# A change to a kernel

A Trainium2 kernel in raw Bass. Each change is traced through the code before it is run; then its result is given, and at the end why.

## The inputs

From the reference program:

~~~python
kernel_name = 'mk_recurrent_d1_jaxref_r4_d7a39b'
~~~

The reference program's inputs, by name, type and shape:

~~~text
L0_attn_hidden_states: float32 [4, 1024, 512]
L0_attn_w_qkvz: float32 [6144, 512]
L0_attn_w_ba: float32 [32, 512]
L0_attn_conv_w: float32 [4096, 4]
L0_attn_dt_bias: float32 [16]
L0_attn_A_log: float32 [16]
L0_attn_norm_weight: float32 [128]
L0_attn_w_out: float32 [512, 2048]
L0_ffn_w_router: float32 [512]
L0_ffn_b_router: float32 []
L0_ffn_norm1_w: float32 [512]
L0_ffn_wv: float32 [512, 512]
L0_ffn_bv: float32 [512]
L0_ffn_wo: float32 [512, 512]
L0_ffn_norm2_w: float32 [512]
L0_ffn_w_gate: float32 [512, 1408]
L0_ffn_w_up: float32 [512, 1408]
L0_ffn_w_down: float32 [1408, 512]
~~~

## The kernel

This version passes the check below. Parts that the changes do not touch are left out, as marked.

~~~python
from contextlib import ExitStack
import numpy as np
import concourse.bass as bass
from concourse import mybir
ALU = mybir.AluOpType
ACT = mybir.ActivationFunctionType
F32 = mybir.dt.float32
F16 = mybir.dt.float16
P = 128
BATCH, T, D = 4, 1024, 512
KT = D // P
FF = 1408
FT = FF // P
NUM_K, NUM_V, TAPS = 8, 16, 4
REP = NUM_V // NUM_K
GROUPS = 2
GK, GV = NUM_K // GROUPS, NUM_V // GROUPS
ROWS_K = 2 * P + 2 * REP * P
GROWS = GK * ROWS_K
HALO = TAPS - 1
PADT = T + HALO
TILE = 256
# ... lines 23 to 29 stand in the diff
BODY_TILES = T // TILE
BODY_CHUNKS = BODY_TILES * CPT
UNITS = BODY_CHUNKS * NB
LEVELS = 7
HALVES = 2
HALF = HEADS // HALVES
PIPE = 3
# ... lines 37 to 39 left out
RMS_EPS = 1e-6
L2_EPS = 1e-6
SCALE = float(P) ** -0.5
C_ID, C_GT, C_ONE, C_LE = range(4)
# ... lines 44 to 46 left out
def constants():
    r = np.arange(P)
    c, m = np.zeros((P, N_CONST, P), np.float32), np.zeros((P, N_MASK, P), np.float16)
    c[:, C_ID] = m[:, M_ID] = np.eye(P)
# ... lines 51 to 53 left out
    c[:, C_ONE] = 1.0
    for i in range(KPB):
        m[:, M_LT + i] = SCALED * (r[:, None] < r[None, :])
        m[:, M_LE + i] = r[:, None] <= r[None, :]
    for lv in range(LEVELS):
        s = 1 << lv
        a, b = r[:, None] // s, r[None, :] // s
        off = (a // 2 == b // 2) & (a % 2 == 1) & (b % 2 == 0)
# ... lines 62 to 150 stand in the diff
            for j in range(NJ):
                dve.wait_ge(s["stat"], NJ * u + j + 1)
                dve.bn_aggr(mv[:, j, :], stats[:, j, :]).then_inc(s["mvs"], 1)
# ... lines 154 to 282 stand in the diff
                i = pe.matmul(bank[2 + f % 2][:], wg_sb[:, k, f * P:(f + 1) * P], h2t[:, u % 2, k, :], start=(k == 0), stop=(k == KT - 1))
            i.then_inc(s["g_ps"], 1)
            if n >= 2:
                pe.wait_ge(s["hid_sb"], n - 1 if f >= 2 else FT * u)
            for k in range(KT):
                i = pe.matmul(bank[4 + f % 2][:], wu_sb[:, k, f * P:(f + 1) * P], h2t[:, u % 2, k, :], start=(k == 0), stop=(k == KT - 1))
            i.then_inc(s["u_ps"], 1)
        def act_gate(act, u, f):
            n = FT * u + f
            act.wait_ge(s["g_ps"], n + 1)
            if f >= 2:
# ... lines 294 to 301 stand in the diff
            dve.wait_ge(s["u_ps"], n + 1)
            dve.wait_ge(s["g_act"], n + 1)
            if u and f == 0:
# ... lines 305 to 441 stand in the diff
    while len(order) < sum(map(len, streams)):
        could = []
        for i, stream in enumerate(streams):
            if at[i] < len(stream):
                after = needs(stream[at[i]])
                if all(a in end for a in after):
                    engine = length(stream[at[i]])[0][0]
                    could.append((max([free.get(engine, 0.0), behind[i]] + [end[a] for a in after]), i))
        first = min(could)[0]
        when, i = min((c for c in could if c[0] <= first + slack), key=lambda c: c[1])
        step = streams[i][at[i]]
# ... lines 453 to 458 left out
        at[i] += 1
        order.append(step)
    return order
def merged(*lists):
    at = [((i + 0.5) / len(steps), n, step) for n, steps in enumerate(lists) for i, step in enumerate(steps)]
    return [step for _, _, step in sorted(at, key=lambda x: x[:2])]
def attention(nc, bank, x, cst, masks, w_qkvz, w_ba, conv_w, dt_bias, a_log, norm_weight, w_out, xt_d, g_d, part_d, out):
    with ExitStack() as ctx:
        def sb(name, shape, dtype=F32):
            return ctx.enter_context(nc.sbuf_tensor(name, shape, dtype))
        def sem(name):
            return ctx.enter_context(nc.semaphore(name))
        con, mask = sb("con", [P, N_CONST, P]), sb("mask", [P, N_MASK, P], F16)
        ident, le, gt, ones = (con[:, i, :] for i in (C_ID, C_LE, C_GT, C_ONE))
# ... lines 473 to 478 left out
        mhalf = sb("mhalf2", [P, 16])
# ... lines 480 to 509 left out
        c_in, c_set = sem("c_in"), sem("c_set")
# ... lines 511 to 521 left out
        s = {n: sem("a_" + n) for n in names}
        first, last = s[names[0]].num, s[names[-1]].num
        def next_round():
            nc.gpsimd.sem_clear(range(first, last + 1))
            nc.all_engine_barrier()
        with nc.Block() as block:
            @block.sync
            def _(sp):
                sp.dma_start(con[:], cst).then_inc(c_in, 16)
                sp.dma_start(mask[:], masks).then_inc(c_in, 16)
                sp.dma_start(nw[:], norm_weight.rearrange("(p a) -> p a", a=1)).then_inc(c_in, 16)
                sp.wait_ge(c_in, 48)
            @block.vector
            def _(dve):
                dve.memset(mhalf[:], -0.5).then_inc(c_set, 1)
                dve.wait_ge(c_set, 1)
        def load_weights(g):
# ... lines 539 to 542 left out
            with nc.Block() as block:
                @block.sync
                def _(sp):
                    for n, (kind, r) in enumerate(loads):
                        if n >= 2:
                            sp.wait_ge(s["wtr_ps"], last_of[n - 2] + 1)
                        if kind == "in":
                            sp.dma_start(stage[n % 2].rearrange("p (a d) -> p a d", a=2), w_qkvz[bass.ds(g * GROWS + r * 2 * P, 2 * P), :].rearrange("(a p) d -> p a d", p=P)).then_inc(s[f"wrow{n % 2}_in"], 16)
                        elif kind == "out":
                            sp.dma_start(stage[n % 2], w_out[r * P:(r + 1) * P, bass.ds(g * (GV * P), GV * P)]).then_inc(s[f"wrow{n % 2}_in"], 16)
                        else:
                            sp.dma_start(stage[n % 2][0:4 * GK, 0:D], w_ba[bass.ds(g * (4 * GK), 4 * GK), :]).then_inc(s[f"wrow{n % 2}_in"], 16)
                    spans = [(0, GK, NUM_K * P, GK * P), (GK, 2 * GK, 0, GK * P), (2 * GK, 4 * GK, 2 * NUM_K * P, GV * P)]
                    for lo, hi, base, width in spans:
                        sp.dma_start(taps[:, lo:hi, :], conv_w[bass.ds(g * width + base, width), :].rearrange("(h p) t -> p h t", p=P)).then_inc(s["small_in"], 16)
                    sp.dma_start(dtb[:], dt_bias[bass.ds(g * GV, GV)].partition_broadcast(P)).then_inc(s["small_in"], 16)
                    sp.dma_start(neg_a[:], a_log[bass.ds(g * GV, GV)].partition_broadcast(P)).then_inc(s["small_in"], 16)
                    sp.wait_ge(s["small_in"], 80)
                @block.tensor
                def _(pe):
                    for i, (n, kind, r, part) in enumerate(steps):
                        pe.wait_ge(s[f"wrow{n % 2}_in"], 16 * (n // 2 + 1))
                        if i >= 2:
                            pe.wait_ge(s["wtr_sb"], i - 1)
                        rows = 4 * GK if kind == "ba" else P
                        for k in range(4):
                            c = (part * 4 + k) * P
                            t = pe.transpose(bank[i % 2][:, k * P:k * P + rows], stage[n % 2][0:rows, c:c + P], ident[0:rows, 0:rows])
                        t.then_inc(s["wtr_ps"], 1)
                @block.vector
                def _(dve):
                    for i, (n, kind, r, part) in enumerate(steps):
                        dve.wait_ge(s["wtr_ps"], i + 1)
                        src = bank[i % 2][:].rearrange("p (k c) -> p k c", k=4)
                        if kind == "in":
                            dve.tensor_copy(wt[:, :, (2 * r + part) * P:(2 * r + part + 1) * P], src).then_inc(s["wtr_sb"], 1)
                        elif kind == "out":
                            dve.tensor_copy(wot[:, part * 4:part * 4 + 4, r * P:(r + 1) * P], src).then_inc(s["wtr_sb"], 1)
                        else:
                            dve.tensor_copy(wba[:], src[:, :, 0:4 * GK]).then_inc(s["wtr_sb"], 1)
                    dve.wait_ge(s["nega"], 1)
                    dve.tensor_scalar(neg_a[:], neg_a[:], -1.0, None, ALU.mult).then_inc(s["nega"], 1)
                @block.scalar
                def _(act):
                    act.wait_ge(s["small_in"], 80)
                    act.activation(neg_a[:], neg_a[:], ACT.Exp).then_inc(s["nega"], 1)
# ... lines 589 to 612 left out
        fills = [step for step in tile_steps if step[0] in ("sums", "keys", "keys back", "values") or step[0] == "product" and step[2] == 0]
# ... lines 614 to 634 left out
        def pe_product(pe, q, par, i, k):
            kind, h = prods[i]
            n = q * NP + i
            if k == 0:
                if i == 0:
                    pe.wait_ge(s[f"x_in{par}"], 16 * (q // 2 + 1))
# ... lines 641 to 654 left out
        def act_product(act, q, par, i):
# ... lines 656 to 658 left out
            if kind in "kqv":
# ... lines 660 to 662 left out
                act.activation(raw[:, f % 2, :], b_p[:, 0:WIN], ACT.Copy).then_inc(s["pj_sb"], 1)
# ... lines 664 to 668 left out
            else:
                act.activation(ba[:, h].rearrange("p k s r -> p (k s r)"), b_p[:, 0:4 * GK], ACT.Copy).then_inc(s["pj_sb"], 1)
        def dve_conv(dve, q, par, i, tap):
            kind, h = feats[i]
            n = q * NF + i
            acc, src = feature(par, kind, h), raw[:, i % 2, tap:tap + TILE]
# ... lines 675 to 699 left out
            pool.tensor_tensor(sq[:], a, a, ALU.mult).then_inc(s["sq_sb"], 1)
# ... lines 701 to 708 left out
            b_tr = tile_bank("sums", j)
# ... lines 710 to 860 left out
        def act_gate(act, c):
            act.wait_ge(s["gc_ps"], c + 1)
            if c >= 2:
                act.wait_ge(s["s_sb"], NB * (c - 1))
                act.wait_ge(s["gs_sb"], 3 * (c - 1))
            act.activation(gex[:, c % 2].rearrange("p a h -> p (a h)"), b_a[:, 0:3 * GV], ACT.Exp).then_inc(s["gc_sb"], 1)
# ... lines 867 to 973 left out
        def each_head(pe, dst, lhsT, rhs, done=None, start=True, stop=True):
# ... lines 975 to 1069 left out
                dve.wait_ge(s["v_sb"], tile * UPT)
# ... lines 1071 to 1141 left out
        def act_squares(act, n):
            act.wait_ge(s["xf_sb"], n + 1)
            if n:
                act.wait_ge(s["rm1_sb"], n)
                act.wait_ge(s["sn_sb"], n)
            for h in range(HEADS):
                i = act.activation(osq[:, h], tq[:, n % 2, h], ACT.Square, accum_out=ssq[:, h:h + 1])
            i.then_inc(s["sn_sb"], 1)
        def pool_rms(pool, n):
            pool.wait_ge(s["sn_sb"], n + 1)
            if n:
                pool.wait_ge(s["xn_sb"], n)
            pool.tensor_scalar(rms[:], ssq[:], 1.0 / P, RMS_EPS, ALU.mult, ALU.add).then_inc(s["rm1_sb"], 1)
            pool.wait_ge(s["rm1_sb"], n + 1)
            pool.tensor_tensor(rms[:], rms[:], mhalf[:, 0:HEADS], ALU.pow).then_inc(s["rm_sb"], 1)
            pool.wait_ge(s["rm_sb"], n + 1)
            pool.tensor_tensor(tq[:, n % 2], tq[:, n % 2], rms[:].unsqueeze(2).broadcast_to([P, HEADS, P]), ALU.mult).then_inc(s["xn_sb"], 1)
# ... lines 1159 to 1289 left out
        order = scheduled([*streams["halves"], streams["tiles"], streams["build"], streams["core"], streams["out"]], length, needs,
                          loose=("tile", "out", "kend", "recall", "query", "eps", "learn", "answer"))
        with nc.Fori(0, GROUPS) as g:
            load_weights(g)
            with nc.Block() as block:
                @block.sync
                def _(sp):
                    load_tile(sp, 0, 0, 0)
                @block.tensor
                def _(pe):
                    for step in tile_steps:
                        pe_tile(pe, 0, 0, step)
                @block.scalar
                def _(act):
                    for step in tile_steps:
                        act_tile(act, 0, 0, step)
                @block.vector
                def _(dve):
                    for step in tile_steps:
                        dve_tile(dve, 0, 0, step)
                @block.gpsimd
                def _(pool):
                    for step in tile_steps:
                        pool_tile(pool, 0, 0, step)
            next_round()
            with nc.Fori(0, BATCH) as b:
                row = b * T
                with nc.Block() as block:
                    @block.sync
                    def _(sp):
                        def load(q):
                            load_tile(sp, q, (q + 1) % 2, b * PADT + ((q + 1) * TILE if q + 1 < BODY_TILES else PADT))
                        load(0)
                        load(1)
                        for c in range(BODY_CHUNKS):
# ... lines 1325 to 1328 left out
                            for dst, src in ((prow, part_d), (grow, g_d), (xrow, x)):
                                sp.dma_start(dst[:], src[bass.ds(row + c * P, P), :]).then_inc(s["rows_in"], 16)
# ... lines 1331 to 1337 left out
                    def _(pe):
# ... lines 1339 to 1374 left out
                    def _(act):
# ... lines 1376 to 1401 left out
                    def _(dve):
# ... lines 1403 to 1427 left out
                    @block.gpsimd
                    def _(pool):
                        for kind, *i in order:
# ... lines 1431 to 1437 left out
                                pool_kend(pool, *i)
                            elif kind == "gated":
                                pool_gate_out(pool, *i)
                            elif kind == "norm":
                                pool_rms(pool, *i)
                            elif kind == "out":
                                if i[1] == GV - 1:
# ... lines 1445 to 1457 stand in the diff
def kernel(**inputs):
    import concourse.bacc as bacc
    from concourse.bass_utils import run_bass_kernel_spmd
    nc = bacc.Bacc("TRN2", target_bir_lowering=False, num_devices=1)
    arrays, args = {}, []
    def give(name, a):
        a = np.ascontiguousarray(a)
        arrays[name] = a
        args.append(nc.dram_tensor(name, a.shape, mybir.dt.from_np(a.dtype), kind="ExternalInput").ap())
    give("x", np.asarray(inputs["L0_attn_hidden_states"]).reshape(BATCH * T, D))
    for name, a in zip(("cst", "masks"), constants()):
        give(name, a)
    for name in _INS:
        give(name, np.asarray(inputs["L0_attn_" + name]))
    for name in _FFN:
        a = np.asarray(inputs["L0_ffn_" + name])
        if name == "b_router":
# ... lines 1475 to 1480 stand in the diff
    r = run_bass_kernel_spmd(nc, [arrays], core_ids=[0])
    return r.results[0]["out"].reshape(BATCH, T, D)
~~~

## The check

Each version is built for the chip and then run in the instruction-level simulator with its race detector on. The run must end, and the outputs must be finite and agree with the reference within bounds. A version can fail by a data race, a semaphore race, a deadlock, NaN or inf, wrong values, a read of memory that it has not written, or a refusal by the build. The simulator fills memory that was never written with NaN and refuses most reads of bytes that still belong to an earlier tile. The race detector takes semaphore waits and drains, with what follows from them, as order. Queue order serves between TensorE's matmuls and transposes, except in the row-tile case below; on another engine it does not order a compute instruction's write after an earlier compute instruction's read, whatever the distance. It also counts as data races, when nothing orders them, two engines on one PSUM bank and 32-partition quadrant, reads included; two matmuls from different row tiles of one tiling mode into one bank and quadrant; and two Pool instructions in which different Q7 cores both read or both write the same 16 partitions, the cores being counted from each operand's start partition. A wait on an engine's compute instruction covers its earlier compute instructions. Most reads of SBUF or PSUM bytes last written under another tensor's name are refused, padding included.

## Change 1, to the kernel above

~~~diff
--- before.py
+++ after.py
@@ -23,7 +23,7 @@
 CPT = TILE // P
 WIN = TILE + HALO
 FTILE = 512
-RUN_TILES = 4
+UNITS_F = BATCH * T // FTILE
 HEADS = 4
 KPB = HEADS // REP
 NB = GV // HEADS
@@ -62,89 +62,101 @@
         m[:, M_L + lv] = (np.eye(P) - off) / SCALED
     m[:, M_L0T] = m[:, M_L].T
     return c, m
-def feed_forward(nc, bank, x, cst, w_router, b_router, norm1_w, wv, bv, wo, norm2_w, w_gate, w_up, w_down, xt_d, g_d, part_d):
+def feed_forward(nc, bank, x, cst, w_router, b_router, norm1_w, wvt, bv, wo, norm2_w, w_gate, w_up, w_down, xt_d, g_d, part_d):
     with ExitStack() as ctx:
         def sb(name, shape, dtype=F32):
             return ctx.enter_context(nc.sbuf_tensor(name, shape, dtype))
         def sem(name):
             return ctx.enter_context(nc.semaphore(name))
         NJ = FTILE // P
-        BUFS = 3
-        ident = sb("f_ident", [P, P])
-        ones = sb("f_ones", [P, P])
-        wv_sb, wo_sb = sb("wv_sb", [P, KT, D]), sb("wo_sb", [P, KT, D])
+        ident, zero = sb("f_ident", [P, P]), sb("f_zero", [P, D])
+        wvt_sb, wo_sb, bvb = sb("wvt_sb", [P, KT, D]), sb("wo_sb", [P, KT, D]), sb("bvb", [P, KT, P])
+        wvo, cbias = sb("wvo", [P, KT, D]), sb("cbias", [P, D])
         wg_sb, wu_sb = sb("wg_sb", [P, KT, FF]), sb("wu_sb", [P, KT, FF])
         wd_sb = sb("wd_sb", [P, FT, D])
         wr_sb, br_sb = sb("wr_sb", [P, D]), sb("br_sb", [P, 1])
         n1_sb, n2_sb, bv_sb = sb("n1_sb", [P, KT]), sb("n2_sb", [P, KT]), sb("bv_sb", [P, KT])
-        eps_sb, mhalf = sb("eps_sb", [P, 1]), sb("mhalf", [P, NJ])
-        xn = sb("xn", [P, BUFS, NJ, D])
-        junk, junk2 = sb("junk", [P, D], F16), sb("junk2", [P, D], F16)
+        mhalf = sb("mhalf", [P, NJ])
+        xn, h = sb("xn", [P, 2, NJ, D]), sb("h", [P, 2, NJ, D])
+        junk, junk2, junk3 = (sb(n, [P, D], F16) for n in ("junk", "junk2", "junk3"))
         stats, mv = sb("stats", [P, NJ, 6]), sb("mv", [P, NJ, 2])
         rstd, ssq, r1 = sb("rstd", [P, NJ]), sb("ssq", [P, NJ]), sb("r1", [P, NJ])
-        score, routed, kept = sb("score", [P, NJ]), sb("routed", [P, BUFS, NJ]), sb("kept", [P, BUFS, NJ])
-        h1 = sb("h1", [P, 2, D])
-        xt, h1t = sb("xt", [P, KT, FTILE]), sb("h1t", [P, KT, FTILE])
-        vt = sb("vt", [P, KT, FTILE])
-        hsq = vt
-        ht, h2t = sb("ht", [P, 2, KT, FTILE]), sb("h2t", [P, 2, KT, FTILE])
-        r2, r2diag = sb("r2", [P, NJ]), sb("r2diag", [P, NJ, P])
+        score, routed, kept = sb("score", [P, NJ]), sb("routed", [P, 3, NJ]), sb("kept", [P, 3, NJ])
+        xt = sb("xt", [P, 2, KT, FTILE])
+        ssh, r2 = sb("ssh", [P, NJ]), sb("r2", [P, NJ])
+        h2 = sb("h2", [P, 2, D])
+        h2t = sb("h2t", [P, 2, KT, FTILE])
         gate = sb("gate", [P, 2, FTILE])
-        zero = gate[:, 0]
         hid = sb("hid", [P, FT, FTILE])
         sel = sb("sel", [P, 2, D])
-        w_in, w_late, z_set, z_out = (sem(n) for n in ("w_in", "w_late", "z_set", "z_out"))
-        names = ["x_in", "stat", "mvs", "var", "rst", "xnd", "sqd", "scr", "r1a", "r1d", "rtd", "kpt", "h1d", "trx", "trh", "xtd", "h1td",
-                 "xt_out", "v_ps", "v_sb", "a_ps", "h_sb", "sq_sb", "ss_ps", "ms_sb", "r2_sb", "r2diag", "r2_ps", "h2_sb", "g_ps", "u_ps", "g_act",
-                 "hid_sb", "d_ps", "xk", "selw", "g_done", "g_out0", "g_out1"]
+        names = ["c_in", "r_in", "w_in", "g_in", "d_in", "z_set", "z_out", "h_set", "bvb", "wvo_ps", "wvo_sb", "cb_ps", "cb_sb",
+                 "x_in0", "x_in1", "x_in2", "x_in3", "stat", "mvs", "var", "rst", "xnd", "sqd", "scr", "r1a", "r1d", "rtd", "kpt", "xc",
+                 "trx", "xtd", "xt_out", "a_ps", "h_sb", "sq_sb", "r2a", "r2d", "h2s", "trh", "h2td", "xk", "hk",
+                 "g_ps", "u_ps", "g_act", "hid_sb", "d_ps", "selw", "g_done", "g_out0", "g_out1"]
         s = {n: sem("f_" + n) for n in names}
         first, last = s[names[0]].num, s[names[-1]].num
         kp = lambda a: a.rearrange("(k p) n -> p k n", p=P)
         tail = xt_d.shape[2] - BATCH * PADT
         zeros = [(xt_d[:, :, b * PADT:b * PADT + HALO], zero[:, 0:KT * HALO].rearrange("p (k c) -> p k c", k=KT)) for b in range(BATCH)]
         zeros += [(xt_d[:, k, BATCH * PADT:], zero[:, 0:tail]) for k in range(KT)]
-        zeros += [(part_d.rearrange("(r p) d -> p r d", p=P), zero.unsqueeze(1).broadcast_to([P, BATCH * T // P, D]))]
-        late = [(wg_sb[:], kp(w_gate)), (wu_sb[:], kp(w_up)), (wd_sb[:], kp(w_down))]
-        early = [(ident[:], cst[:, C_ID, :]), (ones[:], cst[:, C_ONE, :]), (wv_sb[:], kp(wv)), (wo_sb[:], kp(wo)),
-                 (wr_sb[:], w_router.partition_broadcast(P)), (br_sb[:], b_router.partition_broadcast(P)),
-                 (n1_sb[:], norm1_w), (n2_sb[:], norm2_w), (bv_sb[:], bv)]
-        with nc.Block() as block:
-            @block.sync
-            def _(sp):
-                for dst, src in early:
-                    sp.dma_start(dst, src).then_inc(w_in, 16)
-                sp.wait_ge(w_in, 16 * len(early))
-            @block.scalar
-            def _(act):
-                act.wait_ge(w_in, 16 * len(early))
-                for dst, src in late:
-                    act.dma_start(dst, src).then_inc(w_late, 16)
-                act.wait_ge(z_set, 1)
-                for dst, src in zeros:
-                    act.dma_start(dst, src).then_inc(z_out, 16)
-            @block.gpsimd
-            def _(pool):
-                pool.memset(zero, 0.0).then_inc(z_set, 1)
-                pool.memset(eps_sb[:], RMS_EPS)
-                pool.memset(mhalf[:], -0.5)
+        zeros += [(part_d.rearrange("(r p) d -> p r d", p=P), zero[:].unsqueeze(1).broadcast_to([P, BATCH * T // P, D]))]
+        small = [(n1_sb[:], norm1_w), (n2_sb[:], norm2_w), (bv_sb[:], bv)]
+        route = [(wr_sb[:], w_router.partition_broadcast(P)), (br_sb[:], b_router.partition_broadcast(P))]
+        def pe_merge_weights(pe):
+            pe.wait_ge(s["w_in"], 32)
+            for k in range(KT):
+                for e in range(KT):
+                    i = pe.matmul(bank[2 + k][:], wvt_sb[:, e, k * P:(k + 1) * P], wo_sb[:, e, :], start=(e == 0), stop=(e == KT - 1))
+                i.then_inc(s["wvo_ps"], 1)
+            pe.wait_ge(s["bvb"], 1)
+            for e in range(KT):
+                i = pe.matmul(bank[6][:], bvb[:, e, :], wo_sb[:, e, :], start=(e == 0), stop=(e == KT - 1))
+            i.then_inc(s["cb_ps"], 1)
+        def act_merge_weights(act):
+            act.wait_ge(s["c_in"], 16 * (1 + len(small)))
+            for k in range(KT):
+                act.wait_ge(s["wvo_ps"], k + 1)
+                act.activation(wvo[:, k, :], bank[2 + k][:], ACT.Identity, scale=n1_sb[:, k:k + 1]).then_inc(s["wvo_sb"], 1)
+        def dve_spread_bias(dve):
+            dve.wait_ge(s["c_in"], 16 * (1 + len(small)))
+            dve.tensor_copy(bvb[:], bv_sb[:].unsqueeze(2).broadcast_to([P, KT, P])).then_inc(s["bvb"], 1)
+        def dve_bias(dve):
+            dve.wait_ge(s["cb_ps"], 1)
+            dve.tensor_copy(cbias[:], bank[6][:]).then_inc(s["cb_sb"], 1)
         def pool_layernorm(pool, u):
             pool.wait_ge(s["mvs"], NJ * (u + 1))
+            if u:
+                pool.wait_ge(s["xnd"], NJ * u)
             pool.tensor_scalar(rstd[:], mv[:, :, 1], LN_EPS, None, ALU.add).then_inc(s["var"], 1)
             pool.wait_ge(s["var"], u + 1)
             pool.tensor_tensor(rstd[:], rstd[:], mhalf[:], ALU.pow).then_inc(s["rst"], 1)
             pool.wait_ge(s["sqd"], NJ * (u + 1))
             if u:
-                pool.wait_ge(s["h1d"], NJ * u)
+                pool.wait_ge(s["h_sb"], NJ * u)
             pool.tensor_scalar(r1[:], ssq[:], 1.0 / D, RMS_EPS, ALU.mult, ALU.add).then_inc(s["r1a"], 1)
             pool.wait_ge(s["r1a"], u + 1)
             pool.tensor_tensor(r1[:], r1[:], mhalf[:], ALU.pow).then_inc(s["r1d"], 1)
-        def pool_rms(pool, u):
-            pool.wait_ge(s["ms_sb"], u + 1)
-            pool.tensor_tensor(r2[:], r2[:], mhalf[:], ALU.pow).then_inc(s["r2_sb"], 1)
+        def pool_offset(pool, u, j):
+            pool.wait_ge(s["xnd"], NJ * u + j + 1)
+            if u == 0 and j == 0:
+                pool.wait_ge(s["cb_sb"], 1)
+            if u >= 2:
+                pool.wait_ge(s["selw"], NJ * (u - 2) + j + 1)
+            pool.tensor_tensor(h[:, u % 2, j, :], xn[:, u % 2, j, :], cbias[:], ALU.add).then_inc(s["xc"], 1)
+        def pool_rms(pool, u, j):
+            n = NJ * u + j
+            pool.wait_ge(s["sq_sb"], n + 1)
+            if u:
+                pool.wait_ge(s["h2s"], n - NJ + 1)
+            pool.tensor_scalar(r2[:, j:j + 1], ssh[:, j:j + 1], 1.0 / D, RMS_EPS, ALU.mult, ALU.add).then_inc(s["r2a"], 1)
+            pool.wait_ge(s["r2a"], n + 1)
+            pool.tensor_tensor(r2[:, j:j + 1], r2[:, j:j + 1], mhalf[:, 0:1], ALU.pow).then_inc(s["r2d"], 1)
         def dve_stats(dve, u):
-            dve.wait_ge(s["x_in"], 16 * (u + 1))
             for j in range(NJ):
-                dve.bn_stats(stats[:, j, :], xn[:, u % BUFS, j, :]).then_inc(s["stat"], 1)
+                dve.wait_ge(s[f"x_in{j}"], 16 * (u + 1))
+                if u:
+                    dve.wait_ge(s["mvs"], NJ * (u - 1) + j + 1)
+                dve.bn_stats(stats[:, j, :], xn[:, u % 2, j, :]).then_inc(s["stat"], 1)
             if u:
                 dve.wait_ge(s["xnd"], NJ * u)
                 dve.wait_ge(s["var"], u)
@@ -154,129 +166,109 @@
         def dve_normalise(dve, u):
             dve.wait_ge(s["rst"], u + 1)
             for j in range(NJ):
-                rows = xn[:, u % BUFS, j, :]
+                rows = xn[:, u % 2, j, :]
                 dve.tensor_scalar(rows, rows, mv[:, j, 0:1], rstd[:, j:j + 1], ALU.subtract, ALU.mult).then_inc(s["xnd"], 1)
         def dve_router(dve, u):
+            if u == 0:
+                dve.wait_ge(s["r_in"], 16 * len(route))
             for j in range(NJ):
-                n, rows = NJ * u + j, xn[:, u % BUFS, j, :]
+                n, rows = NJ * u + j, xn[:, u % 2, j, :]
                 dve.wait_ge(s["xnd"], n + 1)
                 if n:
                     dve.wait_ge(s["sqd"], n)
                     dve.wait_ge(s["scr"], n)
                 if u and j == 0:
                     dve.wait_ge(s["r1a"], u)
+                    dve.wait_ge(s["rtd"], u)
                 dve.tensor_tensor_reduce(junk[:], rows, rows, 1.0, 0.0, ALU.mult, ALU.add, ssq[:, j:j + 1]).then_inc(s["sqd"], 1)
                 dve.tensor_tensor_reduce(junk2[:], rows, wr_sb[:], 1.0, 0.0, ALU.mult, ALU.add, score[:, j:j + 1]).then_inc(s["scr"], 1)
             dve.wait_ge(s["scr"], NJ * (u + 1))
-            dve.tensor_scalar(routed[:, u % BUFS], score[:], br_sb[:, 0:1], 0.0, ALU.add, ALU.is_gt).then_inc(s["rtd"], 1)
+            if u >= 3:
+                dve.wait_ge(s["selw"], NJ * (u - 2))
+            dve.tensor_scalar(routed[:, u % 3], score[:], br_sb[:, 0:1], 0.0, ALU.add, ALU.is_gt).then_inc(s["rtd"], 1)
             dve.wait_ge(s["rtd"], u + 1)
-            dve.tensor_scalar(kept[:, u % BUFS], routed[:, u % BUFS], -1.0, 1.0, ALU.mult, ALU.add).then_inc(s["kpt"], 1)
+            dve.tensor_scalar(kept[:, u % 3], routed[:, u % 3], -1.0, 1.0, ALU.mult, ALU.add).then_inc(s["kpt"], 1)
         def pe_columns(pe, u, j):
             n = NJ * u + j
+            if n == 0:
+                pe.wait_ge(s["c_in"], 16 * (1 + len(small)))
             pe.wait_ge(s["xnd"], n + 1)
             if n:
                 pe.wait_ge(s["xtd"], n)
-            if u and j == 0:
-                pe.wait_ge(s["h_sb"], KT * u)
             for k in range(KT):
-                i = pe.transpose(bank[0][:, k * P:(k + 1) * P], xn[:, u % BUFS, j, k * P:(k + 1) * P], ident[:])
+                i = pe.transpose(bank[0][:, k * P:(k + 1) * P], xn[:, u % 2, j, k * P:(k + 1) * P], ident[:])
             i.then_inc(s["trx"], 1)
-            pe.wait_ge(s["h1d"], n + 1)
-            if n:
-                pe.wait_ge(s["h1td"], n)
+        def act_columns(act, u, j):
+            if u >= 2 and j == 0:
+                act.wait_ge(s["a_ps"], NJ * (u - 1))
+                act.wait_ge(s["xt_out"], 16 * (u - 1))
+            act.wait_ge(s["trx"], NJ * u + j + 1)
+            act.activation(xt[:, u % 2, :, j * P:(j + 1) * P], bank[0][:].rearrange("p (k c) -> p k c", k=KT), ACT.Copy).then_inc(s["xtd"], 1)
+        def pe_attn(pe, u, j):
+            n = NJ * u + j
+            pe.wait_ge(s["xtd"], n + 1)
+            if n == 0:
+                pe.wait_ge(s["wvo_sb"], KT)
+                pe.wait_ge(s["cb_sb"], 1)
+            if n >= 2:
+                pe.wait_ge(s["h_sb"], n - 1)
+            if u >= 2 and j == 0:
+                pe.wait_ge(s["selw"], NJ * (u - 1))
             for k in range(KT):
-                i = pe.transpose(bank[1][:, k * P:(k + 1) * P], h1[:, j % 2, k * P:(k + 1) * P], ident[:])
-            i.then_inc(s["trh"], 1)
-        def act_columns(act, u, j):
-            if u and j == 0:
-                act.wait_ge(s["h_sb"], KT * u)
-                act.wait_ge(s["xt_out"], 16 * u)
-            act.wait_ge(s["trx"], NJ * u + j + 1)
-            act.activation(xt[:, :, j * P:(j + 1) * P], bank[0][:].rearrange("p (k c) -> p k c", k=KT), ACT.Copy).then_inc(s["xtd"], 1)
-        def dve_norm1(dve, u, j):
+                i = pe.matmul(bank[6 + j % 2][:], xt[:, u % 2, k, j * P:(j + 1) * P], wvo[:, k, :], start=(k == 0), stop=(k == KT - 1))
+            i.then_inc(s["a_ps"], 1)
+        def dve_attn(dve, u, j):
             n = NJ * u + j
             dve.wait_ge(s["r1d"], u + 1)
+            dve.wait_ge(s["xc"], n + 1)
+            dve.wait_ge(s["a_ps"], n + 1)
+            rows = h[:, u % 2, j, :]
+            dve.scalar_tensor_tensor(out=rows, in0=bank[6 + j % 2][:], scalar=r1[:, j:j + 1], in1=rows, op0=ALU.mult, op1=ALU.add).then_inc(s["h_sb"], 1)
+        def act_squares(act, u, j):
+            n = NJ * u + j
+            act.wait_ge(s["h_sb"], n + 1)
+            if n:
+                act.wait_ge(s["sq_sb"], n)
+            if u:
+                act.wait_ge(s["r2a"], n - NJ + 1)
+            act.activation(junk3[:], h[:, u % 2, j, :], ACT.Square, accum_out=ssh[:, j:j + 1]).then_inc(s["sq_sb"], 1)
+        def dve_norm2(dve, u, j):
+            n = NJ * u + j
+            dve.wait_ge(s["r2d"], n + 1)
             if n >= 2:
                 dve.wait_ge(s["trh"], n - 1)
-            dve.tensor_scalar(h1[:, j % 2], xn[:, u % BUFS, j, :], r1[:, j:j + 1], None, ALU.mult).then_inc(s["h1d"], 1)
-        def dve_columns(dve, u, j):
-            dve.wait_ge(s["trh"], NJ * u + j + 1)
-            if u and j == 0:
-                dve.wait_ge(s["v_ps"], KT * u)
-            dve.tensor_tensor(h1t[:, :, j * P:(j + 1) * P], bank[1][:].rearrange("p (k c) -> p k c", k=KT),
-                              n1_sb[:].unsqueeze(2).broadcast_to([P, KT, P]), ALU.mult).then_inc(s["h1td"], 1)
-        def pe_value(pe, u, e):
-            if e == 0:
-                pe.wait_ge(s["h1td"], NJ * (u + 1))
-                pe.wait_ge(s["xtd"], NJ * (u + 1))
-            elif e >= 2:
-                pe.wait_ge(s["v_sb"], KT * u + e - 1)
+            dve.tensor_scalar(h2[:, j % 2, :], h[:, u % 2, j, :], r2[:, j:j + 1], None, ALU.mult).then_inc(s["h2s"], 1)
+        def pe_back(pe, u, j):
+            n = NJ * u + j
+            pe.wait_ge(s["h2s"], n + 1)
+            if n:
+                pe.wait_ge(s["h2td"], n)
             for k in range(KT):
-                i = pe.matmul(bank[e % 2][:], wv_sb[:, k, e * P:(e + 1) * P], h1t[:, k, :], start=(k == 0), stop=(k == KT - 1))
-            i.then_inc(s["v_ps"], 1)
-        def act_value(act, u, e):
-            if u and e == 0:
-                act.wait_ge(s["ss_ps"], u)
-            act.wait_ge(s["v_ps"], KT * u + e + 1)
-            act.activation(vt[:, e, :], bank[e % 2][:], ACT.Identity, bias=bv_sb[:, e:e + 1]).then_inc(s["v_sb"], 1)
-        def pe_attn(pe, u, c):
-            if c == 0:
-                pe.wait_ge(s["v_sb"], KT * (u + 1))
-            elif c >= 2:
-                pe.wait_ge(s["h_sb"], KT * u + c - 1)
-            for k in range(KT):
-                i = pe.matmul(bank[c % 2][:], wo_sb[:, k, c * P:(c + 1) * P], vt[:, k, :], start=(k == 0), stop=(k == KT - 1))
-            i.then_inc(s["a_ps"], 1)
-        def dve_attn(dve, u, c):
-            if c == 0:
-                dve.wait_ge(s["xtd"], NJ * (u + 1))
-                if u > 1:
-                    dve.wait_ge(s["d_ps"], NJ * (u - 1))
-            dve.wait_ge(s["a_ps"], KT * u + c + 1)
-            dve.tensor_tensor(ht[:, u % 2, c, :], bank[c % 2][:], xt[:, c, :], ALU.add).then_inc(s["h_sb"], 1)
-        def act_squares(act, u):
-            act.wait_ge(s["a_ps"], KT * (u + 1))
-            for k in range(KT):
-                act.wait_ge(s["h_sb"], KT * u + k + 1)
-                act.activation(hsq[:, k, :], ht[:, u % 2, k, :], ACT.Square).then_inc(s["sq_sb"], 1)
-        def pe_sums(pe, u):
-            pe.wait_ge(s["sq_sb"], KT * (u + 1))
-            if u > 1:
-                pe.wait_ge(s["selw"], NJ * (u - 1))
-            for j in range(NJ):
-                for k in range(KT):
-                    i = pe.matmul(bank[7][:, j:j + 1], hsq[:, k, j * P:(j + 1) * P], ones[:, 0:1], start=(k == 0), stop=(k == KT - 1))
-            i.then_inc(s["ss_ps"], 1)
-        def act_sums(act, u):
-            act.wait_ge(s["ss_ps"], u + 1)
-            if u:
-                act.wait_ge(s["r2diag"], NJ * u)
-            act.activation(r2[:], bank[7][:, 0:NJ], ACT.Identity, scale=1.0 / D, bias=eps_sb[:, 0:1]).then_inc(s["ms_sb"], 1)
-        def dve_diagonal(dve, u):
-            dve.wait_ge(s["r2_sb"], u + 1)
-            if u:
-                dve.wait_ge(s["r2_ps"], u)
-            for j in range(NJ):
-                dve.tensor_scalar(r2diag[:, j], ident[:], r2[:, j:j + 1], None, ALU.mult).then_inc(s["r2diag"], 1)
-        def pe_factors(pe, u):
-            pe.wait_ge(s["ms_sb"], u + 1)
-            for j in range(NJ):
-                pe.wait_ge(s["r2diag"], NJ * u + j + 1)
-                i = pe.matmul(bank[7][:, j * P:(j + 1) * P], ones[:], r2diag[:, j], start=True, stop=True)
-            i.then_inc(s["r2_ps"], 1)
-        def dve_norm2(dve, u):
-            dve.wait_ge(s["r2_ps"], u + 1)
-            if u > 1:
+                i = pe.transpose(bank[1][:, k * P:(k + 1) * P], h2[:, j % 2, k * P:(k + 1) * P], ident[:])
+            i.then_inc(s["trh"], 1)
+        def dve_back(dve, u, j):
+            n = NJ * u + j
+            dve.wait_ge(s["trh"], n + 1)
+            if u >= 2 and j == 0:
                 dve.wait_ge(s["u_ps"], FT * (u - 1))
-            for k in range(KT):
-                dve.scalar_tensor_tensor(out=h2t[:, u % 2, k, :], in0=ht[:, u % 2, k, :], scalar=n2_sb[:, k:k + 1], in1=bank[7][:],
-                                         op0=ALU.mult, op1=ALU.mult).then_inc(s["h2_sb"], 1)
+            dve.tensor_tensor(h2t[:, u % 2, :, j * P:(j + 1) * P], bank[1][:].rearrange("p (k c) -> p k c", k=KT),
+                              n2_sb[:].unsqueeze(2).broadcast_to([P, KT, P]), ALU.mult).then_inc(s["h2td"], 1)
+        def dve_keep(dve, u, j):
+            n = NJ * u + j
+            rows, keep = xn[:, u % 2, j, :], h[:, u % 2, j, :]
+            dve.wait_ge(s["kpt"], u + 1)
+            dve.wait_ge(s["xc"], n + 1)
+            dve.wait_ge(s["trx"], n + 1)
+            dve.tensor_scalar(rows, rows, kept[:, u % 3, j:j + 1], None, ALU.mult).then_inc(s["xk"], 1)
+            dve.wait_ge(s["xk"], n + 1)
+            dve.wait_ge(s["h2s"], n + 1)
+            dve.scalar_tensor_tensor(out=keep, in0=keep, scalar=routed[:, u % 3, j:j + 1], in1=rows, op0=ALU.mult, op1=ALU.add).then_inc(s["hk"], 1)
         def pe_gate_up(pe, u, f):
             n = FT * u + f
             if f == 0:
-                pe.wait_ge(s["h2_sb"], KT * (u + 1))
+                pe.wait_ge(s["h2td"], NJ * (u + 1))
             if n == 0:
-                pe.wait_ge(w_late, 16 * len(late))
+                pe.wait_ge(s["g_in"], 32)
             if n >= 2:
                 pe.wait_ge(s["g_act"], n - 1)
             for k in range(KT):
@@ -294,8 +286,6 @@
                 act.wait_ge(s["hid_sb"], n - 1)
             elif u:
                 act.wait_ge(s["hid_sb"], FT * u)
-            else:
-                act.wait_ge(z_out, 16 * len(zeros))
             act.activation(gate[:, f % 2, :], bank[2 + f % 2][:], ACT.Silu).then_inc(s["g_act"], 1)
         def dve_hidden(dve, u, f):
             n = FT * u + f
@@ -305,137 +295,150 @@
                 dve.wait_ge(s["d_ps"], NJ * u)
             dve.tensor_tensor(hid[:, f, :], bank[4 + f % 2][:], gate[:, f % 2, :], ALU.mult).then_inc(s["hid_sb"], 1)
         def pe_down(pe, u, j):
-            n, out = NJ * u + j, bank[6 + j % 2]
+            n = NJ * u + j
+            if n == 0:
+                pe.wait_ge(s["d_in"], 16)
             if n >= 2:
                 pe.wait_ge(s["selw"], n - 1)
-            if j == 1:
-                pe.wait_ge(s["h2_sb"], KT * min(u + 2, RUN_TILES))
-            for k in range(KT):
-                pe.matmul(out[:, k * P:(k + 1) * P], ht[:, u % 2, k, j * P:(j + 1) * P], ident[:], start=(k == 0), stop=False, skip_group_check=True)
-            pe.wait_ge(s["hid_sb"], FT * (u + 1))
+            if j == 0:
+                pe.wait_ge(s["h_sb"], NJ * min(u + 2, UNITS_F))
+                pe.wait_ge(s["hid_sb"], FT * (u + 1))
             for f in range(FT):
-                i = pe.matmul(out[:], hid[:, f, j * P:(j + 1) * P], wd_sb[:, f, :], start=False, stop=(f == FT - 1), skip_group_check=True)
+                i = pe.matmul(bank[6 + j % 2][:], hid[:, f, j * P:(j + 1) * P], wd_sb[:, f, :], start=(f == 0), stop=(f == FT - 1))
             i.then_inc(s["d_ps"], 1)
         def dve_select(dve, u, j):
             n = NJ * u + j
             if n >= 2:
                 dve.wait_ge(s[f"g_out{j % 2}"], 16 * (n // 2))
-            dve.wait_ge(s["kpt"], u + 1)
-            dve.tensor_scalar(sel[:, j % 2, :], xn[:, u % BUFS, j, :], kept[:, u % BUFS, j:j + 1], None, ALU.mult).then_inc(s["xk"], 1)
-            dve.wait_ge(s["xk"], n + 1)
+            dve.wait_ge(s["hk"], n + 1)
             dve.wait_ge(s["d_ps"], n + 1)
-            dve.scalar_tensor_tensor(out=sel[:, j % 2, :], in0=bank[6 + j % 2][:], scalar=routed[:, u % BUFS, j:j + 1], in1=sel[:, j % 2, :],
+            dve.scalar_tensor_tensor(out=sel[:, j % 2, :], in0=bank[6 + j % 2][:], scalar=routed[:, u % 3, j:j + 1], in1=h[:, u % 2, j, :],
                                      op0=ALU.mult, op1=ALU.add).then_inc(s["selw"], 1)
         def act_select(act, u, j):
             act.wait_ge(s["selw"], NJ * u + j + 1)
             act.activation(sel[:, j % 2, :], sel[:, j % 2, :], ACT.Silu).then_inc(s["g_done"], 1)
-        columns = [("norm1", 0)] + [step for j in range(NJ) for step in ([("norm1", j + 1)] if j + 1 < NJ else []) + [("columns", j)]]
-        first_half = (columns + [("value", e) for e in range(KT)] + [("attn", c) for c in range(KT)]
-                      + [("sums",), ("factors",), ("norm2",)])
+        front = [("columns", 0), ("columns", 1), ("attn", 0), ("columns", 2), ("attn", 1), ("columns", 3), ("back", 0), ("attn", 2), ("back", 1), ("attn", 3),
+                 ("back", 2), ("back", 3)]
         order = [(step, 0) for step in (("stats",), ("normalise",), ("router",))]
-        for u in range(RUN_TILES + 1):
+        for u in range(UNITS_F + 1):
             lists = []
-            if u < RUN_TILES:
-                lists.append([(step, u) for step in first_half])
+            if u < UNITS_F:
+                lists.append([(step, u) for step in front])
             if u:
                 lists.append([(("gate", f), u - 1) for f in range(FT)])
             order += merged(*lists)
             lists = []
             if u:
                 lists.append([(("down", j), u - 1) for j in range(NJ)])
-            if u + 1 < RUN_TILES:
+            if u + 1 < UNITS_F:
                 lists.append([(step, u + 1) for step in (("stats",), ("normalise",), ("router",))])
             order += merged(*lists)
-        with nc.Fori(0, BATCH * T // (RUN_TILES * FTILE)) as run:
-            row = run * (RUN_TILES * FTILE)
-            column = run * (RUN_TILES * FTILE // T * PADT)
-            with nc.Block() as block:
-                @block.sync
-                def _(sp):
-                    def load(u):
-                        sp.dma_start(xn[:, u % BUFS], x[bass.ds(row + u * FTILE, FTILE), :].rearrange("(j p) d -> p j d", p=P)).then_inc(s["x_in"], 16)
-                    load(0)
-                    for u in range(RUN_TILES + 1):
-                        if u + 1 < RUN_TILES:
-                            if u >= 2:
-                                sp.wait_ge(s["xk"], NJ * (u - 1))
-                                sp.wait_ge(s["h1d"], NJ * (u - 1))
-                            sp.wait_ge(s["x_in"], 16 * (u + 1))
-                            load(u + 1)
-                        if u < RUN_TILES:
-                            sp.wait_ge(s["xtd"], NJ * (u + 1))
-                            at = u * FTILE // T * PADT + HALO + u * FTILE % T
-                            sp.dma_start(xt_d[:, :, bass.ds(column + at, FTILE)], xt[:]).then_inc(s["xt_out"], 16)
-                        if u:
-                            for j in range(NJ):
-                                sp.wait_ge(s["g_done"], NJ * (u - 1) + j + 1)
-                                sp.dma_start(g_d[bass.ds(row + (u - 1) * FTILE + j * P, P), :], sel[:, j % 2, :]).then_inc(s[f"g_out{j % 2}"], 16)
-                    sp.wait_ge(s["xt_out"], 16 * RUN_TILES)
-                    for p in range(2):
-                        sp.wait_ge(s[f"g_out{p}"], 8 * NJ * RUN_TILES)
-                @block.gpsimd
-                def _(pool):
-                    pool_layernorm(pool, 0)
-                    for u in range(RUN_TILES):
-                        pool_rms(pool, u)
-                        if u + 1 < RUN_TILES:
-                            pool_layernorm(pool, u + 1)
-                @block.vector
-                def _(dve):
-                    for (kind, *i), u in order:
-                        if kind == "stats":
-                            dve_stats(dve, u)
-                        elif kind == "normalise":
-                            dve_normalise(dve, u)
-                        elif kind == "router":
-                            dve_router(dve, u)
-                        elif kind == "norm1":
-                            dve_norm1(dve, u, *i)
-                        elif kind == "columns":
-                            dve_columns(dve, u, *i)
-                        elif kind == "attn":
-                            dve_attn(dve, u, *i)
-                        elif kind == "factors":
-                            dve_diagonal(dve, u)
-                        elif kind == "norm2":
-                            dve_norm2(dve, u)
-                        elif kind == "gate":
-                            dve_hidden(dve, u, *i)
-                        elif kind == "down":
-                            dve_select(dve, u, *i)
-                @block.scalar
-                def _(act):
-                    for (kind, *i), u in order:
-                        if kind == "columns":
-                            act_columns(act, u, *i)
-                        elif kind == "value":
-                            act_value(act, u, *i)
-                        elif kind == "sums":
-                            act_squares(act, u)
-                            act_sums(act, u)
-                        elif kind == "gate":
-                            act_gate(act, u, *i)
-                        elif kind == "down":
-                            act_select(act, u, *i)
-                @block.tensor
-                def _(pe):
-                    for (kind, *i), u in order:
-                        if kind == "columns":
-                            pe_columns(pe, u, *i)
-                        elif kind == "value":
-                            pe_value(pe, u, *i)
-                        elif kind == "attn":
-                            pe_attn(pe, u, *i)
-                        elif kind == "sums":
-                            pe_sums(pe, u)
-                        elif kind == "factors":
-                            pe_factors(pe, u)
-                        elif kind == "gate":
-                            pe_gate_up(pe, u, *i)
-                        elif kind == "down":
-                            pe_down(pe, u, *i)
-            nc.gpsimd.sem_clear(range(first, last + 1))
-            nc.all_engine_barrier()
+        with nc.Block() as block:
+            @block.sync
+            def _(sp):
+                def load(u):
+                    for j in range(NJ):
+                        sp.dma_start(xn[:, u % 2, j, :], x[u * FTILE + j * P:u * FTILE + (j + 1) * P, :]).then_inc(s[f"x_in{j}"], 16)
+                def columns_out(u):
+                    sp.wait_ge(s["xtd"], NJ * (u + 1))
+                    at = u * FTILE // T * PADT + HALO + u * FTILE % T
+                    sp.dma_start(xt_d[:, :, at:at + FTILE], xt[:, u % 2]).then_inc(s["xt_out"], 16)
+                load(0)
+                sp.dma_start(ident[:], cst[:, C_ID, :]).then_inc(s["c_in"], 16)
+                for dst, src in small:
+                    sp.dma_start(dst, src).then_inc(s["c_in"], 16)
+                for dst, src in route:
+                    sp.dma_start(dst, src).then_inc(s["r_in"], 16)
+                sp.dma_start(wvt_sb[:], kp(wvt)).then_inc(s["w_in"], 16)
+                sp.dma_start(wo_sb[:], kp(wo)).then_inc(s["w_in"], 16)
+                sp.wait_ge(s["w_in"], 32)
+                sp.dma_start(wg_sb[:], kp(w_gate)).then_inc(s["g_in"], 16)
+                sp.dma_start(wu_sb[:], kp(w_up)).then_inc(s["g_in"], 16)
+                load(1)
+                sp.wait_ge(s["g_in"], 32)
+                sp.dma_start(wd_sb[:], kp(w_down)).then_inc(s["d_in"], 16)
+                columns_out(0)
+                sp.wait_ge(s["d_in"], 16)
+                sp.wait_ge(s["z_set"], 1)
+                for dst, src in zeros:
+                    sp.dma_start(dst, src).then_inc(s["z_out"], 16)
+                for u in range(1, UNITS_F + 1):
+                    if u < UNITS_F:
+                        columns_out(u)
+                    if u + 1 < UNITS_F:
+                        sp.wait_ge(s["hk"], NJ * u)
+                        load(u + 1)
+                    for j in range(NJ):
+                        sp.wait_ge(s["g_done"], NJ * (u - 1) + j + 1)
+                        row = (u - 1) * FTILE + j * P
+                        sp.dma_start(g_d[row:row + P, :], sel[:, j % 2, :]).then_inc(s[f"g_out{j % 2}"], 16)
+                sp.wait_ge(s["z_out"], 16 * len(zeros))
+                sp.wait_ge(s["xt_out"], 16 * UNITS_F)
+                for p in range(2):
+                    sp.wait_ge(s[f"g_out{p}"], 8 * NJ * UNITS_F)
+            @block.gpsimd
+            def _(pool):
+                pool.memset(mhalf[:], -0.5).then_inc(s["h_set"], 1)
+                pool.memset(zero[:], 0.0).then_inc(s["z_set"], 1)
+                pool.wait_ge(s["h_set"], 1)
+                pool_layernorm(pool, 0)
+                for u in range(UNITS_F):
+                    for j in range(NJ):
+                        pool_offset(pool, u, j)
+                    for j in range(NJ):
+                        pool_rms(pool, u, j)
+                    if u + 1 < UNITS_F:
+                        pool_layernorm(pool, u + 1)
+            @block.vector
+            def _(dve):
+                dve_spread_bias(dve)
+                for (kind, *i), u in order:
+                    if kind == "stats":
+                        dve_stats(dve, u)
+                    elif kind == "normalise":
+                        dve_normalise(dve, u)
+                    elif kind == "router":
+                        dve_router(dve, u)
+                        if u == 0:
+                            dve_bias(dve)
+                    elif kind == "attn":
+                        dve_attn(dve, u, *i)
+                    elif kind == "back":
+                        dve_norm2(dve, u, *i)
+                        dve_back(dve, u, *i)
+                        dve_keep(dve, u, *i)
+                    elif kind == "gate":
+                        dve_hidden(dve, u, *i)
+                    elif kind == "down":
+                        dve_select(dve, u, *i)
+            @block.scalar
+            def _(act):
+                act_merge_weights(act)
+                for (kind, *i), u in order:
+                    if kind == "columns":
+                        act_columns(act, u, *i)
+                    elif kind == "attn":
+                        act_squares(act, u, *i)
+                    elif kind == "gate":
+                        act_gate(act, u, *i)
+                    elif kind == "down":
+                        act_select(act, u, *i)
+            @block.tensor
+            def _(pe):
+                pe_merge_weights(pe)
+                for (kind, *i), u in order:
+                    if kind == "columns":
+                        pe_columns(pe, u, *i)
+                    elif kind == "attn":
+                        pe_attn(pe, u, *i)
+                    elif kind == "back":
+                        pe_back(pe, u, *i)
+                    elif kind == "gate":
+                        pe_gate_up(pe, u, *i)
+                    elif kind == "down":
+                        pe_down(pe, u, *i)
+        nc.gpsimd.sem_clear(range(first, last + 1))
+        nc.all_engine_barrier()
 def scheduled(streams, length, needs, loose, slack=SLACK):
     free, end, order = {}, {}, []
     at, behind = [0] * len(streams), [0.0] * len(streams)
@@ -1445,13 +1448,13 @@
                                     pool_out(pool, i[0])
                 next_round()
 def program(nc, x, cst, masks, w_qkvz, w_ba, conv_w, dt_bias, a_log, norm_weight, w_out,
-            w_router, b_router, norm1_w, wv, bv, wo, norm2_w, w_gate, w_up, w_down, out):
+            w_router, b_router, norm1_w, wvt, bv, wo, norm2_w, w_gate, w_up, w_down, out):
     xt_d = nc.dram_tensor("xt_scratch", (P, KT, BATCH * PADT + WIN), F32, kind="Internal").ap()
     g_d = nc.dram_tensor("g_scratch", (BATCH * T, D), F32, kind="Internal").ap()
     part_d = nc.dram_tensor("part_scratch", (BATCH * T, D), F32, kind="Internal").ap()
     with ExitStack() as ctx:
         bank = [ctx.enter_context(nc.psum_tensor(f"bank{i}", [P, 512], F32)) for i in range(8)]
-        feed_forward(nc, bank, x, cst, w_router, b_router, norm1_w, wv, bv, wo, norm2_w, w_gate, w_up, w_down, xt_d, g_d, part_d)
+        feed_forward(nc, bank, x, cst, w_router, b_router, norm1_w, wvt, bv, wo, norm2_w, w_gate, w_up, w_down, xt_d, g_d, part_d)
         attention(nc, bank, x, cst, masks, w_qkvz, w_ba, conv_w, dt_bias, a_log, norm_weight, w_out, xt_d, g_d, part_d, out)
 _INS = ["w_qkvz", "w_ba", "conv_w", "dt_bias", "A_log", "norm_weight", "w_out"]
 _FFN = ["w_router", "b_router", "norm1_w", "wv", "bv", "wo", "norm2_w", "w_gate", "w_up", "w_down"]
@@ -1475,6 +1478,8 @@
             a = a.reshape(1)
         elif name in ("norm1_w", "norm2_w", "bv"):
             a = a.reshape(KT, P).T
+        elif name == "wv":
+            a = a.T
         give(name, a)
     args.append(nc.dram_tensor("out", (BATCH * T, D), F32, kind="ExternalOutput").ap())
     program(nc, *args)
~~~

### Trace

1. The hunks, in order:
- Constants: `RUN_TILES` becomes `UNITS_F` = 4*1024/512 = 8.
- Setup: `wv` becomes `wvt`. New tensors are `wvo`, `bvb`, `cbias`, `h`, `h2`, `junk3`, `ssh`, and a separate `zero`. `xn` drops to two slots and `xt` grows to two. The semaphore list is rewritten, with `x_in0..3` and one `xt_out`.
- Merge helpers: banks 2 to 5 for `wvo`, bank 6 for the bias. Pool gains `pool_offset` and a per-j `pool_rms`.
- Stats, normalise, router: slots u%2 and u%3, with added waits.
- Front: columns, attn, squares, norm2, back and keep on banks 0, 1, 6 and 7.
- Gate and down: waits on `g_in` and `d_in`; the identity matmuls leave down.
- Driver: the `Fori` becomes one unrolled block of 8 units; SP does the weight loads, zeros, x loads and xt and g stores.
- Host: `wv` is given transposed.

2. Space per partition. Weights: `wvt_sb`, `wo_sb`, `wvo` 24576; `wg_sb`, `wu_sb`, `wd_sb` 67584. Activations: `xn`, `h`, `xt`, `h2t` 65536; `hid` 22528; `h2`, `gate`, `sel` 12288. Others: `ident` 512, `zero`, `bvb`, `cbias`, `wr_sb` 8192, three junks 3072, small ones about 400. The total is about 204700 bytes, against about 208 KiB = 212992 after the scratch carveout that the Trainium skill's SBUF page gives. It fits, with roughly 8 KiB left. The 51 semaphores are also modest.

3. Is the algebra kept? `wvt_sb[:, e, k*P:...]` holds wv.T with e on partitions, so the product is sum over e of wv[k,e]*wo[e,n]. `scale=n1_sb[:, k:k+1]` scales row k. `bvb` has equal columns, so bank 6 holds bv@wo on every row. Then h = xn + cbias + r1*(xn@wvo), and the output is routed*(h+d)+kept*xn. This matches the removed code.

4. PSUM banks. Banks 2 to 5 are read by ACT for `wvo`; PE waits `wvo_sb` KT at attn n=0, before its first gate matmul. Bank 6 is read by `dve_bias`; attn n=0 waits `cb_sb`. Bank 6/7 sharing between attn and down: down(0) waits `h_sb` 8, attn(2) waits `selw` 4, and middle units shift by four. The last, down(7), waits `h_sb` 32. Banks 0 and 1 are guarded by `xtd` and `h2td` at n. No collision is found.

5. Does anything cycle? DVE opens with `dve_spread_bias`, so `bvb` arrives; PE then raises `cb_ps`, `dve_bias` follows router(0), and Pool's first offset follows `cb_sb`. Pool finishes `pool_rms(u, 3)` in front(u), before `pool_layernorm(u+1)`, which DVE needs only after front(u). Offset(2,0) waits `selw` 1, which is down(0), placed before front(2). SP's columns_out(0) needs `xtd` 4, which needs no later SP load. The waits close without a cycle.

6. Reuse of small buffers. `stats` waits `mvs`; `mv` waits `xnd` and `var`; `ssq` waits `r1a`; `score` waits `rtd`; `ssh` waits `r2a`; `r2` waits `h2s` n-3. `h` slot u%2 is rewritten after `selw` of unit u-2, and the select that raises it is the last reader. `h2` waits `trh`, and `h2t` waits `u_ps` 11*(u-1). `kept` and `routed` wait `selw` 4*(u-2). All are closed by semaphores.

7. `xn` reload: load(u+1) waits `hk` 4*u. keep(u-1, j) itself waits `xc` and `trx`, and its increment follows the router's reads on DVE. So the slot's data has no remaining reader.

8. Can `x_in0` be met by two loads? The removed code had `sp.wait_ge(s["x_in"], 16 * (u + 1))` before `load(u + 1)`. For u = 1 and later the new loop first runs `columns_out(u)`, which waits `xtd` 4*(u+1). That implies `xnd`, stats, and all of load(u), so load(2) onward is separated. load(1) is not: between it and load(0) stands only `sp.wait_ge(s["w_in"], 32)`, which counts the `wvt` and `wo` transfers. DVE's wait `x_in0` >= 16 then has load(0)'s and load(1)'s increments as candidates. On the chip, every transfer here spans 128 partitions, so the strongly ordered increments of the later weight loads may imply load(0) has landed; by semaphore order alone, nothing states it. This is a suspicion, not yet decisive.

9. The `xt_out` count is the second place. `columns_out(u)` does `sp.wait_ge(s["xtd"], NJ * (u + 1))` and stores `xt[:, u % 2]` with `.then_inc(s["xt_out"], 16)`. The reader's guard is, in `act_columns`, `act.wait_ge(s["xt_out"], 16 * (u - 1))` at u >= 2. First relevant trip, u = 2: ACT waits 16, meaning store 0 has left slot 0. Store 1 is issued after `d_in` 16, `z_set` 1 and `xtd` 8. The `wd_sb` transfer was issued before store 0, so `d_in` says nothing about store 0. The zeros are issued but `z_out` is not waited there. act_columns(1) has no `xt_out` wait at all.

10. So both stores can be in flight when ACT waits for 16. Eight increments of store 0 and eight of store 1 reach it. The Trainium skill's DMA page says that two transfers in flight on one semaphore let a wait pass before the earlier has fully landed, and that one semaphore is needed per in-flight slot. The sixteen SDMA engines finish independently, so queue order on SP does not repair it.

11. Middle trip, u = 5: ACT waits 64, for stores 0 to 3. Store 4 is issued once `xtd` is 20; act_columns(4) had waited only 48, covering stores 0 to 2. Store 3 and store 4 are again unordered. Last trip, u = 7: wait 96, with stores 5 and 6 both possible. In the removed code `xt` was one buffer and ACT waited `16 * u`, so at most one store was ever in flight. Doubling the buffer on one counter removed that.

12. The consequence of passing early is that ACT writes `xt` slot 0 while store 0 still reads it, a data race in kind; but the object at fault is the count, which increments of different transfers can meet.

13. Other DMA counters: `c_in`, `r_in`, `w_in`, `g_in` and `z_out` are waited only at their full totals. `g_out0` and `g_out1` are split by parity, and a store of n+2 follows `selw` of n+2, which waited `g_out` for n. These close.

14. Weighing: arithmetic, space, banks and progress hold. Two counters are shared by transfers in flight: `x_in0..3` between load(0) and load(1), met first, and `xt_out` from u = 2 on every trip, the firmer one. The second rests on no SP wait that covers the earlier store. The remaining doubt is whether the detector credits SP's queue with completion order. The forecast is a semaphore race.

Verdict before the run: it fails with a semaphore race (chance of passing: 24 in 100).

### Result

The version passed the check. It also gave the right result on a Trainium2 chip.

## Why change 1 passed

A near version deadlocked:

~~~text
DeadlockException: Deadlock detected!
simulate(): machine quiescent with 44 timeline(s) still parked — deadlock:
  core 0 I-100: parked on SemWait { wait: SyncWait { sync_type: semaphore, id: 148, ant_name: Some("f_g_done"), wait_mode: sem_ge_imm, wait_value: Some(4), wait_reg: None }, receive_overhead_ns: 0 }
  core 0 I-1958: parked on SemWait { wait: SyncWait { sync_type: semaphore, id: 147, ant_name: Some("f_selw"), wait_mode: sem_ge_imm, wait_value: Some(4), wait_reg: None }, receive_overhead_ns: 8 }
[cut]
~~~

From that version to this one (the hunks that bear on the fault; 2 others are left out):

~~~diff
--- before.py
+++ after.py
@@ -82,5 +82,5 @@
         stats, mv = sb("stats", [P, NJ, 6]), sb("mv", [P, NJ, 2])
         rstd, ssq, r1 = sb("rstd", [P, NJ]), sb("ssq", [P, NJ]), sb("r1", [P, NJ])
-        score, routed, kept = sb("score", [P, NJ]), sb("routed", [P, 2, NJ]), sb("kept", [P, 2, NJ])
+        score, routed, kept = sb("score", [P, NJ]), sb("routed", [P, 3, NJ]), sb("kept", [P, 3, NJ])
         xt = sb("xt", [P, 2, KT, FTILE])
         ssh, r2 = sb("ssh", [P, NJ]), sb("r2", [P, NJ])
@@ -184,9 +184,9 @@
                 dve.tensor_tensor_reduce(junk2[:], rows, wr_sb[:], 1.0, 0.0, ALU.mult, ALU.add, score[:, j:j + 1]).then_inc(s["scr"], 1)
             dve.wait_ge(s["scr"], NJ * (u + 1))
-            if u >= 2:
-                dve.wait_ge(s["selw"], NJ * (u - 1))
-            dve.tensor_scalar(routed[:, u % 2], score[:], br_sb[:, 0:1], 0.0, ALU.add, ALU.is_gt).then_inc(s["rtd"], 1)
+            if u >= 3:
+                dve.wait_ge(s["selw"], NJ * (u - 2))
+            dve.tensor_scalar(routed[:, u % 3], score[:], br_sb[:, 0:1], 0.0, ALU.add, ALU.is_gt).then_inc(s["rtd"], 1)
             dve.wait_ge(s["rtd"], u + 1)
-            dve.tensor_scalar(kept[:, u % 2], routed[:, u % 2], -1.0, 1.0, ALU.mult, ALU.add).then_inc(s["kpt"], 1)
+            dve.tensor_scalar(kept[:, u % 3], routed[:, u % 3], -1.0, 1.0, ALU.mult, ALU.add).then_inc(s["kpt"], 1)
         def pe_columns(pe, u, j):
             n = NJ * u + j
~~~

The riskiest place is `dve_router`, whose wait on DVE's own `selw` sits between the selects. `merged` puts the four downs of unit u-1 at .125, .375, .625 and .875, and stats, normalise and router of u+1 at about .167, .5 and .833. So router(u+1) precedes the fourth select on DVE.

The near version made router(2) wait `NJ * (u - 1)` = 4. Only three selects stand before it, and the fourth is behind it on the same engine, so `f_selw` stays at 3. I-1958, parked on `f_selw` for 4, is likely that DVE wait, ACT's for select 3 or Pool's in `pool_offset(2, 3)`. I-100, on `f_g_done` for 4, is likely SP's store wait downstream.

Here three slots and `dve.wait_ge(s["selw"], NJ * (u - 2))` ask 4 of router(3), after all of down(0), and 20 of router(7), after down(4). That is also exactly the last read of slot u%3, by select(u-3). The rule, from the code: an engine's wait must not need an increment later in its own stream.

`xt` reuse holds too. `act_columns(u)` waits `trx`, hence `xnd`, stats and load(u), which SP issues after store u-2. By the DMA page's strongly ordered increment, load(u)'s full count, on all 16 engines, implies that store has landed.

The trace in hindsight. Steps 9 to 12 went wrong. They took `act.wait_ge(s["xt_out"], 16 * (u - 1))` as the only guard and skipped `act_select`'s `act.wait_ge(s["selw"], NJ * u + j + 1)`, which ACT passes before it: `selw` 4 comes from select 3, behind stats(2) on DVE. For u = 2 this needs load(2), issued after stores 0 and 1.

Step 11's "Store 3 and store 4 are again unordered" is false: load(4) lies between them, and store 4 waits `xtd` 20, which needs it.

Step 10 is right that stores 0 and 1 can overlap, but not that both can be in flight when ACT waits for 16: ACT's earlier `selw` wait for select 1 of unit 0 follows stats of unit 2 on DVE, hence load(2), issued after both stores. Step 14 repeats the error in "`xt_out` from u = 2 on every trip" and "no SP wait that covers the earlier store": from store 2 on, SP's `xtd` wait covers the earlier store through the load between them.

Step 8 left open what closes: `w_in` 32, over two 128-partition transfers issued after load(0), implies load(0) on every engine. The passing version has neither fault.

Step 5 said "The waits close without a cycle" without placing router among the downs, the place of the near version's deadlock; step 6 checked that wait only for reuse.

To carry over. When one engine's steps are interleaved by a merge, place each wait on that engine's own semaphore in the merged order and count the increments before it. Before calling a shared DMA count unsafe, follow every wait that the waiting engine has already passed, directly or through other engines, including full waits on DMAs issued after the counted ones on the same queue over the same engines.
